# A change to a kernel

A Trainium2 kernel in raw Bass. Each change is traced through the code before it is run; then its result is given, and at the end why.

## The inputs

From the reference program:

~~~python
kernel_name = 'mk_macaron_d1_jaxref_r8_01b902'
~~~

The reference program's inputs, by name, type and shape:

~~~text
L0_attn_x: float32 [1, 1024, 256]
L0_attn_ln1_g: float32 [256]
L0_attn_ln1_b: float32 [256]
L0_attn_ln2_g: float32 [256]
L0_attn_ln2_b: float32 [256]
L0_attn_tm_g: float32 [256]
L0_attn_tm_b: float32 [256]
L0_attn_time_decay: float32 [256]
L0_attn_time_first: float32 [256]
L0_attn_Wk: float32 [256, 256]
L0_attn_Wv: float32 [256, 256]
L0_attn_Wr: float32 [256, 256]
L0_attn_Wo: float32 [256, 256]
L0_attn_bo: float32 [256]
L0_attn_cm_g: float32 [256]
L0_attn_cm_b: float32 [256]
L0_attn_Wck: float32 [256, 1024]
L0_attn_Wcv: float32 [1024, 256]
L0_attn_Wcr: float32 [256, 256]
L0_ffn_norm1_w: float32 [256]
L0_ffn_norm2_w: float32 [256]
L0_ffn_wq: float32 [256, 2048]
L0_ffn_wk: float32 [256, 512]
L0_ffn_wv: float32 [256, 512]
L0_ffn_wo: float32 [2048, 256]
L0_ffn_gate_w: float32 [256, 8]
L0_ffn_w1: float32 [8, 256, 512]
L0_ffn_w3: float32 [8, 256, 512]
L0_ffn_w2: float32 [8, 512, 256]
~~~

## The kernel

This version passes the check below. Parts that the changes do not touch are left out, as marked.

~~~python
from contextlib import ExitStack
import numpy as np
import concourse.bass as bass
from concourse import mybir
F32 = mybir.dt.float32
F32R = mybir.dt.float32r
BF16 = mybir.dt.bfloat16
I32 = mybir.dt.int32
U32 = mybir.dt.uint32
ALU = mybir.AluOpType
ACT = mybir.ActivationFunctionType
AX = mybir.AxisListType
P = 128
T, D = 1024, 256
NT, DC = T // P, D // P
HEADS, KVH, HD = 16, 4, 128
REP = HEADS // KVH
# ... lines 18 to 21 left out
RI = 1024
IC = RI // P
HALF = 512
SCALE = float(1.0 / np.sqrt(HD))
# ... lines 26 to 33 left out
def group_order(more):
    steps = {}
    def add(engine, step, us, place, *before):
        steps[step] = (engine, us, place + DUE.get(step[0], 0.0), [x for x in before if x in steps])
# ... lines 38 to 41 left out
    add("Pool", ("wo_split", 0, 0), 4.4, 0)
    for i in range(NT + (EARLY if more else 0)):
# ... lines 44 to 65 left out
        for k in range(2):
            add("PE", ("out", i, k), 0.64, i + 1.3 + 0.2 * k, ("attn_low", i, 0), ("added", i, k - 1), ("out", i - 1, 1),
                ("wo_split", 0, 0))
            add("DVE", ("added", i, k), 0.95 if more or not k else 1.4, i + 1.3 + 0.2 * k, ("out", i, k), ("added", i, k - 1), ("added", i - 1, 1))
    for n, (w, k, at) in enumerate(blocks):
        before = [(what, *blocks[n - 1][:2]) for what in ("project", "crossed", "straight", "rotated")] if n else [None] * 4
# ... lines 72 to 90 left out
    for step, before in later:
# ... lines 92 to 97 left out
        for step, (engine, us, at, before) in steps.items():
# ... lines 99 to 111 left out
        engine, us, _, _ = steps[step]
# ... lines 113 to 123 left out
    found, n, last = {}, 0, [None, None]
# ... lines 125 to 145 left out
def constants():
    inv = (1.0 / THETA ** (np.arange(0, HD, 2, dtype=np.float32) / np.float32(HD))).astype(np.float32)
# ... lines 148 to 153 left out
    before = (r[:, None] < r[None, :]).astype(np.float32)
# ... lines 155 to 167 left out
def macaron(nc, a, out, scratch):
    xs_dram, ys_dram, xsave_dram = scratch
    with ExitStack() as ctx:
        def sb(name, shape, dt=F32, c=ctx):
            return c.enter_context(nc.sbuf_tensor(name, shape, dt))
        def sem(name):
            return ctx.enter_context(nc.semaphore(name))
        ps = ctx.enter_context(nc.psum_tensor("ps", [P, 8, 512], F32))
# ... lines 176 to 185 left out
        with ExitStack() as phase:
            sb("x_place_too", [P, NT, D], c=phase)
            kT_low0 = sb("kT_low0", [P, IC // 2, HALF], F32R, c=phase)
            kT_high = sb("kT_high", [P, IC, HALF], F32R, c=phase)
        probs = sb("probs", [P, 2, REP, T])
# ... lines 191 to 200 left out
        small = sb("small", [P, C_ALL])
        cols = sb("cols", [P, 2, 8])
        gate = sb("gate", [P, DC, E])
        stats = sb("stats", [P, NT, 6])
        meanvar = sb("meanvar", [P, NT, 2])
        mean = sb("mean", [P, NT])
        var = sb("var", [P, 2, NT])
        std = sb("std", [P, 2, NT])
        rstd = sb("rstd", [P, 2, NT])
        negmax = sb("negmax", [P, 8])
        rowsum = sb("rowsum", [P, 4 * REP])
# ... lines 212 to 221 stand in the diff
            queriesT = sb("queriesT", [P, 2, REP, T], F32R, c=phase)
            straight = sb("straight", [P, 2, HALF], c=phase)
# ... lines 224 to 229 stand in the diff
            w3 = experts[:, :, DC * F:2 * DC * F].rearrange("p e (c n) -> p e c n", c=DC)
            w2 = experts[:, :, 2 * DC * F:].rearrange("p e (c n) -> p e c n", c=FC)
            logits = sb("logits", [P, NT, E], c=phase)
            work = sb("work", [P, NT, E], c=phase)
            pick = sb("pick", [P, 2, NT, E], c=phase)
            both = sb("both", [P, NT, E], BF16, c=phase)
            top = sb("top", [P, 2, NT], c=phase)
            key = sb("key", [P, NT], c=phase)
            wts = sb("wts", [P, 2, NT], c=phase)
            count = sb("count", [P, E], c=phase)
            cube = sb("cube", [P, NS, E], c=phase)
            tiles = sb("tiles", [P, E], c=phase)
            first = sb("first", [P, E], c=phase)
            slotf = sb("slotf", [P, 2, NT], c=phase)
            slot = sb("slot", [P, 2, NT], U32, c=phase)
            ownerf = sb("ownerf", [P, NS], c=phase)
            owner = sb("owner", [P, NS], I32, c=phase)
            with ExitStack() as tiles_phase:
# ... lines 248 to 253 stand in the diff
            Wck = sb("Wck", [P, DC, RI], c=phase)
# ... lines 255 to 261 stand in the diff
            decay = sb("decay", [P, HALF], c=phase)
            vsum = sb("vsum", [P, 4], c=phase)
            vmix = sb("vmix", [P, 2], c=phase)
            vwide = sb("vwide", [P, DC, P], c=phase)
            u = sb("u", [P, D], c=phase)
            rg = sb("rg", [P, 2, HALF], c=phase)
            ck_parts = sb("ck_parts", [P, 2, DC, RI], F32R, c=phase)
            cv_parts = sb("cv_parts", [P, 2, IC, D], F32R, c=phase)
            cr_parts = sb("cr_parts", [P, 2, DC, D], F32R, c=phase)
            xT_parts = sb("xT_parts", [P, 2, DC, 1 + T], F32R, c=phase)
        relu = mixT[:].rearrange("p c (k n) -> p (c k) n", k=2)
        crossed4 = flat[:, 0:NT * D].rearrange("p (k n) -> p k n", k=4)
# ... lines 274 to 277 left out
        S = {}
        for name in (
            "square_in consts_in experts_in x_in cols_in zeros_set zeros_out qkv_in wo_in rwkv_in left_in saved x_back stored "
            "h_ready owner_ready dve_step consts_ready var_ready std_ready y_ready turned xT_ready "
            "w_split wo_split projected_qk projected_v cross_ready straight_ready rotated qk_ready v_high v_low "
# ... lines 283 to 288 left out
            "mix_ready v_done decay_done decay_used vw_ready u_done u_ready r_done r_ready r_used ck_done ck_relu ck_sq "
            "rows_in shift_ready gained scaled biased kT_high kT_ready ck_split ck_split_low xT_high xT_low "
            "cv_done cv_sig cv_used x_final out_ready"
        ).split():
# ... lines 293 to 299 left out
        xsave = xsave_dram.rearrange("(t p) d -> p t d", p=P)
        xs_tiles = xs_dram.rearrange("(n p) d -> p n d", p=P)
        ys_tiles = ys_dram.rearrange("(n p) d -> p n d", p=P)
        wq_d = a["L0_ffn_wq"].rearrange("(c p) (g n) -> p c g n", p=P, g=KVH)
        wk_d = a["L0_ffn_wk"].rearrange("(c p) (g n) -> p c g n", p=P, g=KVH)
        wv_d = a["L0_ffn_wv"].rearrange("(c p) (g n) -> p c g n", p=P, g=KVH)
        wo_d = a["L0_ffn_wo"].rearrange("(g r p) d -> p g r d", p=P, g=KVH)
# ... lines 307 to 314 left out
        class Group:
            def __init__(self, f, g, order):
                self.gg = f * KVH + g
                self.users, _ = slot_users(order)
                self.first = first = order is FIRST
                self.qk0 = 10 * KVH * f + (0 if first else 6 + 10 * g)
# ... lines 321 to 324 left out
                self.v0 = 2 * (KVH * f + (0 if first else g + 1))
# ... lines 326 to 334 left out
        def qk_place(what, k):
            if what == "k":
                return REP * HD, k, keysT[:, :, k * HALF:(k + 1) * HALF]
            half = int(what[1])
            return k * HD, half, queriesT[:, :, k, half * HALF:(half + 1) * HALF]
        block = ctx.enter_context(nc.Block())
        @block.sync
        def _(sp):
            sp.dma_start(x, x_dram).then_inc(S["x_in"], 16)
            sp.dma_start(square[:], a["c_square"].rearrange("p (k n) -> p k n", k=3)).then_inc(S["square_in"], 16)
            def load_constants():
                for n, name in enumerate(("L0_ffn_norm1_w", "L0_ffn_norm2_w", "L0_attn_tm_g", "L0_attn_tm_b",
                                          "L0_attn_cm_g", "L0_attn_cm_b", "L0_attn_time_first", "L0_attn_time_decay")):
                    with nc.allow_non_contiguous_dma(reason="256 single features"):
                        sp.dma_start(cols[:, :, n], column(name)).then_inc(S["cols_in"], 16)
                sp.dma_start(rope[:], a["c_rope"].rearrange("p (k t) -> p k t", k=2)).then_inc(S["consts_in"], 16)
                sp.dma_start(small[:], a["c_small"]).then_inc(S["consts_in"], 16)
                sp.dma_start(gate[:], chunks("L0_ffn_gate_w")).then_inc(S["consts_in"], 16)
            def load_expert(e):
                sp.dma_start(w1[:, e], a["L0_ffn_w1"][e].rearrange("(c p) n -> p c n", p=P)).then_inc(S["experts_in"], 16)
                sp.dma_start(w3[:, e], a["L0_ffn_w3"][e].rearrange("(c p) n -> p c n", p=P)).then_inc(S["experts_in"], 16)
                sp.dma_start(w2[:, e], a["L0_ffn_w2"][e].rearrange("(c p) n -> p c n", p=P)).then_inc(S["experts_in"], 16)
            def attention_weights(f):
                def load(g, first=False):
                    gg = f * KVH + g
                    sp.dma_start(w_in[:, :, 0:REP * HD], wq_d[:, :, bass.ds(g, 1), :]).then_inc(S["qkv_in"], 16)
                    sp.dma_start(w_in[:, :, REP * HD:REP * HD + HD], wk_d[:, :, bass.ds(g, 1), :]).then_inc(S["qkv_in"], 16)
                    sp.dma_start(w_in[:, :, REP * HD + HD:], wv_d[:, :, bass.ds(g, 1), :]).then_inc(S["qkv_in"], 16)
# ... lines 363 to 372 stand in the diff
                    load(g)
            def load_xs(k, par):
                sp.dma_start(xs[:, par, :], xs_tiles[:, bass.ds(2 * k + par, 1), :]).then_inc(xs_in[par], 16)
            def store_ys(f, k, par):
                sp.wait_ge(S["ys_ready"], NS * f + 2 * k + par + 1)
                sp.dma_start(ys_tiles[:, bass.ds(2 * k + par, 1), :], ys[:, par, :]).then_inc(ys_out[par], 16)
            def moe(f):
                sp.wait_ge(S["out_ps"], 2 * NT * KVH * (f + 1))
                sp.wait_ge(S["squared"], NT * (f + 1))
                for e in range(RES, E):
                    load_expert(e)
                sp.wait_ge(S["scattered"], 16 * 16 * (f + 1))
                for par in range(2):
                    load_xs(0, par)
                sp.dma_start(x, x_dram if f == 0 else xsave).then_inc(S["x_back"], 16)
                sp.wait_ge(S["xs_turned"], NS * f + 1)
                load_xs(1, 0)
                with sp.Fori(0, (NS - 3) // 2) as k:
                    sp.wait_ge(S["xs_turned"], NS * f + 2 * k + 2)
                    load_xs(k + 1, 1)
                    store_ys(f, k, 0)
                    sp.wait_ge(S["xs_turned"], NS * f + 2 * k + 3)
# ... lines 395 to 398 left out
                store_ys(f, k, 1)
                store_ys(f, k + 1, 0)
                if f == 0:
                    sp.wait_ge(gathered[NT - 1], 32)
                    for n, name in enumerate(("ln1_g", "ln1_b", "ln2_g", "ln2_b", "bo")):
                        sp.dma_start(rows[:, n, :], a["L0_attn_" + name].rearrange("(a d) -> a d", a=1)
                                     .broadcast_to([P, D])).then_inc(S["rows_in"], 16)
                    for tile, src in ((Wv, "L0_attn_Wv"), (Wr, "L0_attn_Wr"), (Wo, "L0_attn_Wo"),
                                      (Wck, "L0_attn_Wck"), (Wcv, "L0_attn_Wcv"), (Wcr, "L0_attn_Wcr")):
                        sp.dma_start(tile[:], chunks(src)).then_inc(S["rwkv_in"], 16)
            attention_weights(0)
# ... lines 410 to 417 stand in the diff
            for t in range(NT):
                sp.wait_ge(S["out_ready"], t + 1)
                sp.dma_start(out_dram[:, t, :], x[:, t, :]).then_inc(S["stored"], 16)
            sp.wait_ge(S["stored"], 16 * NT)
            for par in range(2):
                sp.wait_ge(ys_out[par], 16 * 2 * PAR[par])
        @block.gpsimd
        def _(pool):
            pool.memset(back, 0.0).then_inc(S["zeros_set"], 1)
            pool.wait_ge(S["zeros_set"], 1)
            pool.wait_ge(S["x_in"], 16)
            pool.wait_ge(S["wo_in"], 16)
# ... lines 430 to 433 left out
            def split(g_n, dst, src, arrived, need, signal):
                pool.wait_ge(S[arrived], need * (g_n + 1))
                one = ones[:, 0:1].rearrange("p (a b) -> p a b", a=1).broadcast_to([P, src.shape[1], src.shape[2]])
                pool.tensor_tensor(dst[:, 0], src, one, ALU.mult).then_inc(S[signal], 1)
                pool.wait_ge(S[signal], 2 * g_n + 1)
                pool.tensor_tensor(dst[:, 1], src, dst[:, 0].bitcast(F32), ALU.subtract).then_inc(S[signal], 1)
            def group(f, g, order):
                grp = Group(f, g, order)
                for what, i, k in order["Pool"]:
                    if what == "wo_split":
                        continue
                    if what == "w_split":
                        pool.wait_ge(S["projected_qk"], grp.qk_n(("q1", REP - 1)) + 1)
                        split(grp.gg + 1, w_qkv, w_in[:], "qkv_in", 48, "w_split")
# ... lines 448 to 458 left out
                    if what == "times_sines":
                        pool.tensor_tensor(across, across, rope[:, 1, half * HALF:(half + 1) * HALF], ALU.mult
                                           ).then_inc(S["sines_in"], 1)
                        continue
                    r = n - len(_first) * (f + 1)
                    pool.tensor_tensor(across, across, rope[:, 1, half * HALF:(half + 1) * HALF], ALU.mult
                                       ).then_inc(S["rotated"], 1)
                    pool.wait_ge(S["rotated"], 3 * r + 1)
                    pool.wait_ge(S["straight_ready"], n + 1)
                    pool.tensor_tensor(dst[:, 0], direct, across, ALU.add).then_inc(S["rotated"], 1)
                    pool.wait_ge(S["rotated"], 3 * r + 2)
                    pool.tensor_tensor(direct, direct, across, ALU.add).then_inc(S["rotated"], 1)
                    pool.wait_ge(S["rotated"], 3 * r + 3)
                    pool.tensor_tensor(dst[:, 1], direct, dst[:, 0].bitcast(F32), ALU.subtract).then_inc(S["qk_ready"], 1)
# ... lines 473 to 483 stand in the diff
            def split_w2(f, tau, par):
                e = pool.value_load(owner[0:1, bass.ds(tau, 1)], min_val=0, max_val=E - 1)
                pool.wait_ge(S["w2_high"], NS * f + tau + 1)
                pool.tensor_tensor(parts2[:, par, 1], experts[:, bass.ds(e, 1), 2 * DC * F:], parts2[:, par, 0].bitcast(F32),
                                   ALU.subtract).then_inc(S["w2_low"], 1)
            def moe(f):
                pool.wait_ge(S["routed"], f + 1)
                if f == 0:
                    pool.wait_ge(S["zeros_out"], 32)
                for t in range(NT):
                    for k in range(TOPK):
# ... lines 495 to 514 left out
            def rwkv():
                pool.wait_ge(S["rows_in"], 16 * 5)
                add_bias(1)
                for n, (parts, weights) in enumerate(((ck_parts, Wck), (cv_parts, Wcv), (cr_parts, Wcr))):
                    pool.wait_ge(S["ck_split"], n + 1)
                    pool.tensor_tensor(parts[:, 1], weights[:], parts[:, 0].bitcast(F32), ALU.subtract
                                       ).then_inc(S["ck_split_low"], 1)
                add_bias(3)
                pool.wait_ge(S["xT_high"], 1)
                pool.tensor_tensor(xT_parts[:, 1, :, 0:1], xT[:, :, 0:1], xT_parts[:, 0, :, 0:1].bitcast(F32), ALU.subtract
                                   ).then_inc(S["xT_low"], 1)
                for t in range(NT):
                    place = slice(1 + t * P, 1 + (t + 1) * P)
# ... lines 528 to 533 stand in the diff
            attention(1)
            moe(1)
        @block.scalar
        def _(act):
            n_std = [0]
            def sqrt(k=1):
                n_std[0] += 1
                act.wait_ge(S["var_ready"], n_std[0])
                act.activation(std[:, 0:k, :], var[:, 0:k, :], ACT.Sqrt).then_inc(S["std_ready"], 1)
            def group(f, g, order):
                grp = Group(f, g, order)
                gg = grp.gg
                for what, i, k in order["ACT"]:
# ... lines 547 to 570 left out
                        m, r = (i % 2) * REP + k, (i % 4) * REP + k
                        if order is FIRST and (f, i, k) == (0, 1, 0):
                            act.wait_ge(S["zeros_out"], 32)
                        act.wait_ge(S["max_ready"], n + 1)
                        act.activation(probs[:, i % 2, k, 0:w],
                                       ps[:, 2 * slot_n:2 * slot_n + 2, :].rearrange("p b n -> p (b n)")[:, 0:w], ACT.Exp,
                                       bias=negmax[:, m:m + 1], accum_out=rowsum[:, r:r + 1]).then_inc(S["exp_done"], 1)
                    if what == "high":
                        m = turns_before(i) + k
                        act.wait_ge(S["turn_done"], TURNS * gg + m + 1)
                        act.activation(probsT[:, m % 3, 0, :], ps[:, 4 + m % 2, :], ACT.Copy).then_inc(S["probsT_high"], 1)
# ... lines 582 to 590 stand in the diff
                if f == 0:
                    act.wait_ge(S["cols_in"], 16 * 8)
                for t in range(NT):
                    act.wait_ge(S["turned"], NT * TURN_OF[f] + t + 1)
                    for c in range(DC):
                        last = act.activation(tokT[:, 0, c, t * P:(t + 1) * P], ps[:, 4 + t % 4, c * P:(c + 1) * P],
                                              ACT.Copy, scale=cols[:, c, N1:N1 + 1])
                    last.then_inc(S["tokT_high"], 1)
                group(f, 0, FIRST)
                with act.Fori(0, KVH - 1) as g:
                    group(f, g, ORDERS[True])
                group(f, KVH - 1, ORDERS[False])
            def expert(tau):
                return act.value_load(owner[0:1, bass.ds(tau, 1)], min_val=0, max_val=E - 1)
            def split_up(f, tau, par):
                e = expert(tau)
                if not isinstance(tau, int) or tau >= 2:
                    act.wait_ge(S["up_done"], NS * f + tau - 1)
                for k in range(2):
                    block = slice(k * DC * F, (k + 1) * DC * F)
                    act.activation(parts13[:, par, 0, block], experts[:, bass.ds(e, 1), block], ACT.Copy
                                   ).then_inc(S["w13_high"], 1)
# ... lines 613 to 661 left out
            def rwkv():
# ... lines 663 to 667 left out
                for n in range(4):
                    th, hc = divmod(n, 2)
                    if n:
                        act.wait_ge(S["decay_used"], n)
                    act.activation(decay[:], leftv[:, th * HALF:(th + 1) * HALF], ACT.Exp,
                                   scale=cols[:, hc, TD:TD + 1]).then_inc(S["decay_done"], 1)
                    if n < 3:
                        parts, weights = ((ck_parts, Wck), (cv_parts, Wcv), (cr_parts, Wcr))[n]
                        act.activation(parts[:, 0], weights[:], ACT.Copy).then_inc(S["ck_split"], 1)
                for n in range(NT // 2):
                    act.wait_ge(S["r_done"], n + 1)
                    if n >= 2:
                        act.wait_ge(S["r_used"], n - 1)
                    act.activation(rg[:, n % 2, :], ps[:, 4 + n % 2, :], ACT.Sigmoid).then_inc(S["r_ready"], 1)
                sqrt()
                for t in range(NT):
                    act.wait_ge(S["gained"], t + 1)
                    act.activation(y[:, t, :], y[:, t, :], ACT.Copy, scale=rstd[:, 0, t:t + 1]).then_inc(S["scaled"], 1)
                sqrt()
                second_norm(1)
                act.activation(xT_parts[:, 0, :, 0:1], xT[:, :, 0:1], ACT.Copy).then_inc(S["xT_high"], 1)
                for t in range(NT):
                    place = slice(1 + t * P, 1 + (t + 1) * P)
# ... lines 691 to 696 stand in the diff
                            act.wait_ge(S["ck_done"], n + 1)
                            if n >= 4:
                                act.wait_ge(S["kT_ready"], n - 3)
                            act.activation(relu[:, n % 4, :], ps[:, n % 4, :], ACT.Relu).then_inc(S["ck_relu"], 1)
                        if ic:
                            n -= 1
                            act.wait_ge(S["ck_sq"], n + 1)
                            if th:
                                act.wait_ge(S["cv_done"], 4)
                            act.activation(kT_high[:, ic - 1, :], relu[:, n % 4, :], ACT.Copy).then_inc(S["kT_high"], 1)
                    for t in range(4):
                        n = th * 4 + t
# ... lines 709 to 715 stand in the diff
            rwkv()
            sqrt(2)
            attention(1)
            moe(1)
        @block.vector
        def _(dve):
            steps = [0]
            def link(ins):
                steps[0] += 1
                ins.then_inc(S["dve_step"], 1)
                dve.wait_ge(S["dve_step"], steps[0])
# ... lines 727 to 736 left out
            def normalise(dst, src, row=0, signal=False):
                for t in range(NT):
                    last = dve.tensor_scalar(dst[:, t, :], src[:, t, :], meanvar[:, t, 0:1], rstd[:, row, t:t + 1],
                                             ALU.subtract, ALU.mult)
# ... lines 741 to 744 left out
            def scale_rows(dst, src, row, signal):
                for t in range(NT):
                    last = dve.tensor_scalar(dst[:, t, :], src[:, t, :], rstd[:, row, t:t + 1], None, ALU.mult)
# ... lines 748 to 751 left out
            def two_norms(eps1, eps2):
                link(dve.tensor_scalar(var[:, 0, :], meanvar[:, :, 1], eps1, None, ALU.add))
                link(dve.reciprocal(std[:, 0, :], var[:, 0, :]))
                link(dve.tensor_tensor(var[:, 1, :], meanvar[:, :, 1], std[:, 0, :], ALU.mult))
# ... lines 756 to 760 left out
            def take_turned(gain, bias=None):
                u0 = NT * n_turn[0]
                n_turn[0] += 1
                for t in range(NT):
                    dve.wait_ge(S["turned"], u0 + t + 1)
                    src = ps[:, 4 + t % 4, 0:D].rearrange("p (c n) -> p c n", c=DC)
                    for c in range(DC):
                        dst = xT[:, c, 1 + t * P:1 + (t + 1) * P]
                        g = cols[:, c, gain:gain + 1]
                        if bias is None:
                            last = dve.tensor_scalar(dst, src[:, c, :], g, None, ALU.mult)
                        else:
                            last = dve.tensor_scalar(dst, src[:, c, :], g, cols[:, c, bias:bias + 1], ALU.mult, ALU.add)
# ... lines 774 to 779 left out
            def attention(f):
                if f == 0:
                    for t in range(NT):
                        last = dve.bn_stats(stats[:, t, :], x[:, t, :])
                    link(last)
                aggregate()
                two_norms(EPS, EPS)
                for t in range(NT):
                    dve.tensor_scalar(h[:, t, :], x[:, t, :], meanvar[:, t, 0:1], rstd[:, 0, t:t + 1],
                                      ALU.subtract, ALU.mult).then_inc(S["h_ready"], 1)
                if f == 0:
                    dve.wait_ge(S["cols_in"], 16 * 8)
                    dve.wait_ge(S["consts_in"], 16 * 3)
                u0 = NT * n_turn[0]
                n_turn[0] += 1
                for t in range(NT):
                    dve.wait_ge(S["tokT_high"], NT * f + t + 1)
                    for c in range(DC):
                        place = slice(t * P, (t + 1) * P)
                        last = dve.scalar_tensor_tensor(
                            out=tokT[:, 1, c, place], in0=ps[:, 4 + t % 4, c * P:(c + 1) * P], scalar=cols[:, c, N1:N1 + 1],
                            in1=tokT[:, 0, c, place].bitcast(F32), op0=ALU.mult, op1=ALU.subtract)
                    last.then_inc(S["xT_ready"], 1)
                group(f, 0, FIRST)
                with dve.Fori(0, KVH - 1) as g:
                    group(f, g, ORDERS[True])
                group(f, KVH - 1, ORDERS[False])
                dve.wait_ge(S["out_added"], REP * NT * KVH * (f + 1))
            def group(f, g, order):
                grp = Group(f, g, order)
                gg = grp.gg
                for what, i, k in order["DVE"]:
                    if what == "straight":
# ... lines 813 to 817 left out
                        dve.scalar_tensor_tensor(out=direct, in0=ps[:, 2 * s, :],
                                                 scalar=SCALE if i == "k" else 1.0,
                                                 in1=rope[:, 0, half * HALF:(half + 1) * HALF],
                                                 op0=ALU.mult, op1=ALU.mult).then_inc(S["straight_ready"], 1)
# ... lines 822 to 854 left out
                    if what == "added":
# ... lines 856 to 858 left out
                        for hd in (2 * k, 2 * k + 1):
                            if hd:
                                dve.wait_ge(S["out_added"], REP * (NT * gg + i) + hd)
                            dve.scalar_tensor_tensor(out=h[:, i, :], in0=ps[:, 6 + i % 2, (hd % 2) * D:(hd % 2 + 1) * D],
                                                     scalar=rowinv[:, m + hd:m + hd + 1], in1=h[:, i, :],
                                                     op0=ALU.mult, op1=ALU.add).then_inc(S["out_added"], 1)
                        if k == 1 and order is ORDERS[False]:
                            dve.wait_ge(S["out_added"], REP * (NT * gg + i + 1))
                            dve.scalar_tensor_tensor(out=w_in[:, 0, 0:D], in0=h[:, i, :], scalar=1.0 / D, in1=h[:, i, :],
                                                     op0=ALU.mult, op1=ALU.mult, accum_out=var[:, 1, i:i + 1]
                                                     ).then_inc(S["squared"], 1)
            def route(f):
# ... lines 871 to 874 left out
                for k in range(TOPK):
                    src = logits if k == 0 else work
                    if k == 1:
                        link(dve.scalar_tensor_tensor(out=work[:], in0=pick[:, 0], scalar=-BIG, in1=logits[:],
                                                      op0=ALU.mult, op1=ALU.add))
                    link(dve.tensor_reduce(top[:, k, :], src[:], AX.X, ALU.max))
                    link(dve.tensor_tensor(pick[:, k], src[:], bc(top[:, k, :]), ALU.is_equal))
                    link(dve.tensor_tensor(pick[:, k], pick[:, k], keys, ALU.mult))
# ... lines 883 to 889 left out
                link(dve.tensor_tensor(wts[:, 1, :], key[:], wts[:, 0, :], ALU.mult))
# ... lines 891 to 896 left out
                link(dve.tensor_tensor(sq, tiles[:].rearrange("p (o e) -> p o e", o=1).broadcast_to([P, E, E]),
                                       small[:, C_BEFORE:C_BEFORE + E * E].rearrange("p (e k) -> p e k", e=E), ALU.mult))
                link(dve.tensor_reduce(first[:], sq, AX.X, ALU.add))
                link(dve.tensor_scalar(count[:], first[:], float(P), None, ALU.mult))
                link(dve.tensor_tensor(work[:], ps[:, 1, 0:NT * E].rearrange("p (t e) -> p t e", t=NT),
                                       count[:].rearrange("p (o e) -> p o e", o=1).broadcast_to([P, NT, E]), ALU.add))
                for k in range(TOPK):
                    link(dve.tensor_tensor(pick[:, k], pick[:, k], work[:], ALU.mult))
# ... lines 905 to 913 left out
            def split_up(f, tau, par, e):
                for k in range(2):
                    block = slice(k * DC * F, (k + 1) * DC * F)
# ... lines 917 to 919 left out
            def take_xs(f, tau, par):
                dve.wait_ge(S["xsT_high"], NS * f + tau + 1)
                for c in range(DC):
                    last = dve.scalar_tensor_tensor(
                        out=xsT[:, par, 1, c, :], in0=ps[:, 4 + par, c * P:(c + 1) * P], scalar=cols[:, c, N2:N2 + 1],
                        in1=xsT[:, par, 0, c, :].bitcast(F32), op0=ALU.mult, op1=ALU.subtract)
                last.then_inc(S["xsT_ready"], 1)
            def gate_hid(f, tau, par):
                dve.wait_ge(S["silu_done"], NS * f + tau + 1)
                dve.tensor_tensor(hid[:, par, :], gated[:, par, :], ps[:, 2 * par + 1, :], ALU.mult).then_inc(S["hid_ready"], 1)
# ... lines 930 to 938 left out
            def moe(f):
# ... lines 940 to 973 left out
                for t in range(NT):
                    dve.wait_ge(gathered[t], 32 * (f + 1))
                    for k in range(TOPK):
                        link(dve.scalar_tensor_tensor(out=h[:, t, :], in0=back[:, k, t, :], scalar=wts[:, k, t:t + 1],
                                                      in1=h[:, t, :], op0=ALU.mult, op1=ALU.add))
                    last = dve.scalar_tensor_tensor(out=x[:, t, :], in0=h[:, t, :], scalar=0.5, in1=x[:, t, :],
                                                    op0=ALU.mult, op1=ALU.add)
# ... lines 981 to 987 left out
            def shift():
                dve.scalar_tensor_tensor(out=mean[:], in0=meanvar[:, :, 0], scalar=-1.0, in1=rstd[:, 0, :],
                                         op0=ALU.mult, op1=ALU.mult).then_inc(S["shift_ready"], 1)
# ... lines 991 to 1001 left out
            def rwkv():
# ... lines 1003 to 1006 left out
                def first_gain(t):
                    dve.scalar_tensor_tensor(out=y[:, t, :], in0=h[:, t, :], scalar=rstd[:, 1, t:t + 1], in1=rows[:, 0, :],
                                             op0=ALU.mult, op1=ALU.mult).then_inc(S["scaled"], 1)
                biased_moments(0, first_gain)
                take_turned(TMG, TMB)
                link(dve.tensor_scalar(vmix[:], cols[:, :, TF], -1.0, 1.0, ALU.mult, ALU.add))
                for c in range(DC):
                    link(dve.tensor_scalar(mixT[:, c, :], xT[:, c, 0:T], vmix[:, c:c + 1], None, ALU.mult))
                    dve.scalar_tensor_tensor(out=mixT[:, c, :], in0=xT[:, c, 1:1 + T], scalar=cols[:, c, TF:TF + 1],
                                             in1=mixT[:, c, :], op0=ALU.mult, op1=ALU.add).then_inc(S["mix_ready"], 1)
                for n in range(4):
                    th, hc = divmod(n, 2)
                    dve.wait_ge(S["v_done"], n + 1)
                    dve.wait_ge(S["decay_done"], n + 1)
                    dve.tensor_tensor_reduce(out=decay[:], in0=ps[:, n, :], in1=decay[:], scale=1.0, scalar=0.0,
                                             op0=ALU.mult, op1=ALU.add, accum_out=vsum[:, 2 * hc + th:2 * hc + th + 1]
# ... lines 1023 to 1026 left out
                for c in range(DC):
                    dve.tensor_scalar(vwide[:, c, :], ones[:], vmix[:, c:c + 1], None, ALU.mult).then_inc(S["vw_ready"], 1)
                dve.wait_ge(S["u_done"], 1)
                link(dve.tensor_tensor(u[:], ps[:, 0, 0:D], rows[:, 4, :], ALU.add))
                wide = u[:].rearrange("p (o d) -> p o d", o=1).broadcast_to([P, 2, D])
                for n in range(NT // 2):
                    dve.wait_ge(S["r_ready"], n + 1)
                    r2 = rg[:, n % 2, :].rearrange("p (k d) -> p k d", k=2)
                    link(dve.tensor_tensor(r2, r2, wide, ALU.mult))
# ... lines 1036 to 1042 left out
                def second_gain(t):
                    dve.scalar_tensor_tensor(out=y[:, t, :], in0=h[:, t, :], scalar=meanvar[:, t, 0:1], in1=rows[:, 2, :],
                                             op0=ALU.subtract, op1=ALU.mult).then_inc(S["gained"], 1)
                biased_moments(1, second_gain)
                take_turned(CMG, CMB)
                for th in range(2):
                    for ic in range(IC + 1):
                        n = th * IC + ic
                        if ic < IC:
                            dve.wait_ge(S["ck_relu"], n + 1)
                            dve.tensor_tensor(relu[:, n % 4, :], relu[:, n % 4, :], relu[:, n % 4, :], ALU.mult
                                              ).then_inc(S["ck_sq"], 1)
                        if ic:
                            n -= 1
                            low = (kT_low0, kT_low1)[(ic - 1) // 4][:, (ic - 1) % 4, :]
                            dve.wait_ge(S["kT_high"], n + 1)
                            dve.tensor_tensor(low, relu[:, n % 4, :], kT_high[:, ic - 1, :].bitcast(F32), ALU.subtract
                                              ).then_inc(S["kT_ready"], 1)
# ... lines 1061 to 1067 stand in the diff
                        last = dve.bn_stats(stats[:, n, :], x[:, n, :])
                link(last)
                dve.sem_inc(S["x_final"], 1)
            attention(0)
            moe(0)
            rwkv()
            attention(1)
            moe(1)
        @block.tensor
        def _(pe):
            n_turn = [0]
# ... lines 1079 to 1093 left out
            def attention(f):
                turn_tokens()
                pe.wait_ge(S["xT_ready"], NT * n_turn[0])
                group(f, 0, FIRST)
                with pe.Fori(0, KVH - 1) as g:
                    group(f, g, ORDERS[True])
                group(f, KVH - 1, ORDERS[False])
            def products(dst, lhsT, rhs, start, stop):
                pe.matmul(dst, lhsT[0], rhs[0], start=start, stop=False)
                pe.matmul(dst, lhsT[1], rhs[0], start=False, stop=False)
                return pe.matmul(dst, lhsT[0], rhs[1], start=False, stop=stop)
            def parts(tensor, *index):
                index += (slice(None),) * (len(tensor.shape) - 2 - len(index))
                return [tensor[(slice(None), part) + index] for part in range(2)]
            def group(f, g, order):
                grp = Group(f, g, order)
                gg = grp.gg
                every = slice(None)
                for step in order["PE"]:
# ... lines 1113 to 1124 left out
                    if what == "project" and i == "v":
                        if k == 0:
                            pe.wait_ge(S["w_split"], 2 * (gg + (2 if order is not FIRST else 1)))
                        for t in range(4 * k, 4 * k + 4):
                            dst = ps[:, 2 * s, (t % 4) * HD:(t % 4 + 1) * HD]
                            for c in range(DC):
                                last = products(dst, parts(tokT, c, slice(t * P, (t + 1) * P)),
                                                parts(w_qkv, c, slice(REP * HD + HD, None)), c == 0, c == DC - 1)
                        last.then_inc(S["projected_v"], 1)
                    elif what == "project":
                        pe.wait_ge(S["w_split"], 2 * (gg + (1 if i == "q1" or order is FIRST else 2)))
                        col, half, _ = qk_place(i, k)
                        for c in range(DC):
                            last = products(ps[:, 2 * s, :], parts(w_qkv, c, slice(col, col + HD)),
                                            parts(tokT, c, slice(half * HALF, (half + 1) * HALF)), c == 0, c == DC - 1)
                        last.then_inc(S["projected_qk"], 1)
                    if what == "scores":
# ... lines 1142 to 1147 left out
                        q = parts(queriesT, k, slice(i * P, (i + 1) * P))
                        for b in range(i // 4 + 1):
                            n1 = min(512, w - 512 * b)
                            last = products(ps[:, 2 * s + b, 0:n1], q, parts(keysT, slice(512 * b, 512 * b + n1)),
# ... lines 1152 to 1165 left out
                    if what == "values":
# ... lines 1167 to 1173 left out
                        last = products(ps[:, 6 + i % 2, :], parts(values, k, every), [probsT[:, m % 3, 0], probsT[:, m % 3, 1]],
# ... lines 1175 to 1177 left out
                    if what == "out":
                        if k == 0:
                            if i == 0:
                                pe.wait_ge(S["wo_split"], 2 * (gg + 1))
# ... lines 1182 to 1184 left out
                        for hd in (2 * k, 2 * k + 1):
                            last = products(ps[:, 6 + i % 2, (hd % 2) * D:(hd % 2 + 1) * D],
                                            [attnT[:, i % 2, part, hd * P:(hd + 1) * P] for part in range(2)],
                                            parts(w_o, hd, every), True, True)
# ... lines 1189 to 1194 left out
            def up(f, tau, par):
                pe.wait_ge(S["xsT_ready"], NS * f + tau + 1)
                for k in range(2):
                    pe.wait_ge(S["w13_low"], 2 * (NS * f + tau) + k + 1)
                    for c in range(DC):
                        block = slice((k * DC + c) * F, (k * DC + c + 1) * F)
                        last = products(ps[:, 2 * par + k, :], [xsT[:, par, part, c, :] for part in range(2)],
# ... lines 1202 to 1208 left out
            def down(f, tau, par):
# ... lines 1210 to 1213 left out
                for c in range(FC):
                    last = products(ps[:, 7, 0:D], [hidT[:, par, part, c * P:(c + 1) * P] for part in range(2)],
# ... lines 1216 to 1258 left out
            def rwkv():
                turn_tokens()
                pe.wait_ge(S["rwkv_in"], 16 * 6)
                for n in range(4):
                    th, hc = divmod(n, 2)
                    if hc == 0:
                        pe.wait_ge(S["xT_ready"], NT * n_turn[0] - 4 * (1 - th))
                    for c in range(DC):
                        last = pe.matmul(ps[:, n, :], Wv[:, c, hc * P:(hc + 1) * P], xT[:, c, 1 + th * HALF:1 + (th + 1) * HALF],
# ... lines 1268 to 1270 left out
                for n in range(NT // 2):
                    if n >= 2:
                        pe.wait_ge(S["r_ready"], n - 1)
                    for k in range(2):
                        t = 2 * n + k
                        for c in range(DC):
                            last = pe.matmul(ps[:, 4 + n % 2, k * D:(k + 1) * D], mixT[:, c, t * P:(t + 1) * P], Wr[:, c, :],
                                             start=(c == 0), stop=(c == DC - 1))
                    last.then_inc(S["r_done"], 1)
                    if n == 1:
                        pe.wait_ge(S["vw_ready"], 2)
                        for c in range(DC):
                            last = pe.matmul(ps[:, 0, 0:D], vwide[:, c, :], Wo[:, c, :], start=(c == 0), stop=(c == DC - 1))
                        last.then_inc(S["u_done"], 1)
# ... lines 1285 to 1291 stand in the diff
                    pe.wait_ge(S["xT_low"], 1 + 4 * (th + 1))
                    for ic in range(IC):
                        n = th * IC + ic
                        if n >= 4:
                            pe.wait_ge(S["ck_relu"], n - 3)
                        for c in range(DC):
                            last = products(ps[:, n % 4, :], parts(ck_parts, c, slice(ic * P, (ic + 1) * P)),
# ... lines 1299 to 1313 stand in the diff
            moe(0)
            rwkv()
            attention(1)
            moe(1)
_INS = ["L0_attn_x", "L0_attn_ln1_g", "L0_attn_ln1_b", "L0_attn_ln2_g", "L0_attn_ln2_b", "L0_attn_tm_g",
        "L0_attn_tm_b", "L0_attn_time_decay", "L0_attn_time_first", "L0_attn_Wv", "L0_attn_Wr", "L0_attn_Wo",
        "L0_attn_bo", "L0_attn_cm_g", "L0_attn_cm_b", "L0_attn_Wck", "L0_attn_Wcv", "L0_attn_Wcr",
        "L0_ffn_norm1_w", "L0_ffn_norm2_w", "L0_ffn_wq", "L0_ffn_wk", "L0_ffn_wv", "L0_ffn_wo",
        "L0_ffn_gate_w", "L0_ffn_w1", "L0_ffn_w3", "L0_ffn_w2"]
def kernel(**inputs):
    import concourse.bacc as _bacc
# ... lines 1325 to 1340 left out
~~~

## The check

Each version is built for the chip and then run in the instruction-level simulator with its race detector on. The run must end, and the outputs must be finite and agree with the reference within bounds. A version can fail by a data race, a semaphore race, a deadlock, NaN or inf, wrong values, a read of memory that it has not written, or a refusal by the build. The simulator fills memory that was never written with NaN and refuses most reads of bytes that still belong to an earlier tile.

## Change 1, to the kernel above

~~~diff
--- before.py
+++ after.py
@@ -212,10 +212,6 @@
         rowinv = sb("rowinv", [P, 4 * REP])
         with ExitStack() as phase:
             sb("resident", [P, RES, 3 * DC * F], c=phase)
-            w_in = sb("w_in", [P, DC, REP * HD + 2 * HD], c=phase)
-            w_qkv = sb("w_qkv", [P, 2, DC, REP * HD + 2 * HD], F32R, c=phase)
-            wo_in = sb("wo_in", [P, REP, D], c=phase)
-            w_o = sb("w_o", [P, 2, REP, D], F32R, c=phase)
             tokT = sb("tokT", [P, 2, DC, T], F32R, c=phase)
             keysT = sb("keysT", [P, 2, T], F32R, c=phase)
             values = sb("values", [P, 2, NT, HD], F32R, c=phase)
@@ -224,6 +220,10 @@
             crossed = sb("crossed", [P, 2, HALF], c=phase)
             probsT = sb("probsT", [P, 3, 2, REP * P], F32R, c=phase)
             attnT = sb("attnT", [P, 2, 2, REP * P], F32R, c=phase)
+            w_in = sb("w_in", [P, DC, REP * HD + 2 * HD], c=phase)
+            w_qkv = sb("w_qkv", [P, 2, DC, REP * HD + 2 * HD], F32R, c=phase)
+            wo_in = sb("wo_in", [P, REP, D], c=phase)
+            w_o = sb("w_o", [P, 2, REP, D], F32R, c=phase)
         with ExitStack() as phase:
             experts = sb("experts", [P, E, 3 * DC * F], c=phase)
             w1 = experts[:, :, 0:DC * F].rearrange("p e (c n) -> p e c n", c=DC)
@@ -248,6 +248,7 @@
                 parts13 = sb("parts13", [P, 2, 2, 2 * DC * F], F32R, c=tiles_phase)
                 parts2 = sb("parts2", [P, 2, 2, FC * D], F32R, c=tiles_phase)
             xT = sb("xT", [P, DC, 1 + T], c=phase)
+            kT_low1 = sb("kT_low1", [P, IC // 2, HALF], F32R, c=phase)
             Wv = sb("Wv", [P, DC, D], c=phase)
             Wr = sb("Wr", [P, DC, D], c=phase)
             Wo = sb("Wo", [P, DC, D], c=phase)
@@ -255,7 +256,6 @@
             Wcv = sb("Wcv", [P, IC, D], c=phase)
             Wcr = sb("Wcr", [P, DC, D], c=phase)
             rows = sb("rows", [P, 5, D], c=phase)
-            kT_low1 = sb("kT_low1", [P, IC // 2, HALF], F32R, c=phase)
         with ExitStack() as phase:
             sb("resident_too", [P, RES, 3 * DC * F], c=phase)
             mixT = sb("mixT", [P, DC, T], c=phase)
@@ -363,10 +363,17 @@
                     if first:
                         load_constants()
                     sp.dma_start(wo_in[:], wo_d[:, bass.ds(g, 1), :, :]).then_inc(S["wo_in"], 16)
-                load(0, f == 0)
                 if f == 0:
+                    load(0, True)
                     for e in range(RES):
                         load_expert(e)
+                else:
+                    sp.wait_ge(S["ck_split_low"], 3)
+                    sp.wait_ge(S["r_done"], NT // 2)
+                    sp.wait_ge(S["u_done"], 1)
+                    load(0)
+                    sp.wait_ge(S["x_final"], 1)
+                    sp.dma_start(xsave, x).then_inc(S["saved"], 16)
                 with sp.Fori(1, KVH) as g:
                     sp.wait_ge(S["w_split"], 2 * (f * KVH + g))
                     sp.wait_ge(S["wo_split"], 2 * (f * KVH + g))
@@ -410,8 +417,6 @@
             moe(0)
             sp.wait_ge(S["turned"], 3 * NT)
             sp.dma_start(leftv, a["c_left"]).then_inc(S["left_in"], 16)
-            sp.wait_ge(S["x_final"], 1)
-            sp.dma_start(xsave, x).then_inc(S["saved"], 16)
             attention_weights(1)
             sp.wait_ge(S["saved"], 16)
             moe(1)
@@ -473,11 +478,15 @@
                 if order is ORDERS[True]:
                     pool.wait_ge(S["out_ps"], 2 * NT * (grp.gg + 1))
                     split(grp.gg + 1, w_o, wo_in[:], "wo_in", 16, "wo_split")
-            def attention(f):
+            def first_weights(f):
                 pool.wait_ge(S["w_split"], 2 * KVH * f + 1)
                 pool.tensor_tensor(w_qkv[:, 1], w_in[:], w_qkv[:, 0].bitcast(F32), ALU.subtract).then_inc(S["w_split"], 1)
+            def attention(f):
+                if f == 0:
+                    first_weights(f)
                 group(f, 0, FIRST)
-                split(f * KVH, w_o, wo_in[:], "wo_in", 16, "wo_split")
+                if f == 0:
+                    split(f * KVH, w_o, wo_in[:], "wo_in", 16, "wo_split")
                 with pool.Fori(0, KVH - 1) as g:
                     group(f, g, ORDERS[True])
                 group(f, KVH - 1, ORDERS[False])
@@ -528,6 +537,8 @@
                     pool.wait_ge(S["xT_high"], t + 2)
                     pool.tensor_tensor(xT_parts[:, 1, :, place], xT[:, :, place], xT_parts[:, 0, :, place].bitcast(F32),
                                        ALU.subtract).then_inc(S["xT_low"], 1)
+                first_weights(1)
+                split(KVH, w_o, wo_in[:], "wo_in", 16, "wo_split")
             attention(0)
             moe(0)
             rwkv()
@@ -582,9 +593,12 @@
                     if what == "attn_high":
                         act.wait_ge(S["pv_done"], NT * gg + i + 1)
                         act.activation(attnT[:, i % 2, 0, :], ps[:, 6 + i % 2, :], ACT.Copy).then_inc(S["attnT_high"], 1)
-            def attention(f):
+            def first_weights(f):
                 act.wait_ge(S["qkv_in"], 48 * (KVH * f + 1))
                 act.activation(w_qkv[:, 0], w_in[:], ACT.Copy).then_inc(S["w_split"], 1)
+            def attention(f):
+                if f == 0:
+                    first_weights(f)
                 for t in range(NT):
                     act.wait_ge(S["h_ready"], NT * f + t + 1)
                     act.activation(y[:, t, :], h[:, t, :], ACT.Copy, scale=rstd[:, 1, t:t + 1]).then_inc(S["y_ready"], 1)
@@ -691,6 +705,8 @@
                     act.wait_ge(S["xT_ready"], 3 * NT + t + 1)
                     act.activation(xT_parts[:, 0, :, place], xT[:, :, place], ACT.Copy).then_inc(S["xT_high"], 1)
                 for th in range(2):
+                    if th:
+                        first_weights(1)
                     for ic in range(IC + 1):
                         n = th * IC + ic
                         if ic < IC:
@@ -709,7 +725,7 @@
                         act.wait_ge(S["cv_done"], n + 1)
                         if n >= 2:
                             act.wait_ge(S["cv_used"], n - 1)
-                        act.activation(rg[:, n % 2, 0:D], ps[:, 4 + n % 2, D:2 * D], ACT.Sigmoid).then_inc(S["cv_sig"], 1)
+                        act.activation(rg[:, n % 2, 0:D], ps[:, 4 + n % 4, D:2 * D], ACT.Sigmoid).then_inc(S["cv_sig"], 1)
             sqrt(2)
             attention(0)
             moe(0)
@@ -1061,7 +1077,7 @@
                     for t in range(4):
                         n = th * 4 + t
                         dve.wait_ge(S["cv_sig"], n + 1)
-                        link(dve.tensor_tensor(rg[:, n % 2, D:2 * D], rg[:, n % 2, 0:D], ps[:, 4 + n % 2, 0:D], ALU.mult))
+                        link(dve.tensor_tensor(rg[:, n % 2, D:2 * D], rg[:, n % 2, 0:D], ps[:, 4 + n % 4, 0:D], ALU.mult))
                         link(dve.tensor_tensor(h[:, n, :], h[:, n, :], rg[:, n % 2, D:2 * D], ALU.add))
                         dve.tensor_tensor(x[:, n, :], x[:, n, :], h[:, n, :], ALU.add).then_inc(S["cv_used"], 1)
                         dve.wait_ge(S["cv_used"], n + 1)
@@ -1285,7 +1301,7 @@
                 turn_tokens()
                 def receptance(n):
                     for c in range(DC):
-                        products(ps[:, 4 + n % 2, D:2 * D], parts(xT_parts, c, slice(1 + n * P, 1 + (n + 1) * P)),
+                        products(ps[:, 4 + n % 4, D:2 * D], parts(xT_parts, c, slice(1 + n * P, 1 + (n + 1) * P)),
                                  parts(cr_parts, c), c == 0, c == DC - 1)
                 pe.wait_ge(S["ck_split_low"], 3)
                 for th in range(2):
@@ -1299,15 +1315,15 @@
                                             parts(xT_parts, c, slice(th * HALF, (th + 1) * HALF)), c == 0, c == DC - 1)
                         last.then_inc(S["ck_done"], 1)
                     for t in range(4):
+                        if th:
+                            pe.wait_ge(S["cv_used"], t + 1)
+                        receptance(th * 4 + t)
+                    pe.wait_ge(S["kT_ready"], IC * (th + 1))
+                    for t in range(4):
                         n = th * 4 + t
-                        if n >= 2:
-                            pe.wait_ge(S["cv_used"], n - 1)
-                        receptance(n)
-                        if t == 0:
-                            pe.wait_ge(S["kT_ready"], IC * (th + 1))
                         for ic in range(IC):
                             place = slice(t * P, (t + 1) * P)
-                            last = products(ps[:, 4 + n % 2, 0:D], [kT_high[:, ic, place], (kT_low0, kT_low1)[ic // 4][:, ic % 4, place]],
+                            last = products(ps[:, 4 + n % 4, 0:D], [kT_high[:, ic, place], (kT_low0, kT_low1)[ic // 4][:, ic % 4, place]],
                                             parts(cv_parts, ic), ic == 0, ic == IC - 1)
                         last.then_inc(S["cv_done"], 1)
             attention(0)
~~~

### Trace

1. Hunks in order.
- Attention overlay: `w_in`, `w_qkv`, `wo_in`, `w_o` move from just after `resident` to the end, after `attnT`.
- Expert overlay: `kT_low1` moves from after `rows` to between `xT` and `Wv`.
- SP: the f=1 `load(0)` is now issued after waits on `ck_split_low` 3, `r_done` 4 and `u_done` 1. `xsave` moves behind it.
- Pool: `first_weights(1)` and `split(KVH, w_o, ...)` move to the end of `rwkv`.
- ACT: `first_weights(1)` moves to the start of th=1 in the channel mix.
- ACT, DVE, PE: `ps` banks `4 + n % 2` become `4 + n % 4`. PE runs four `receptance` calls before the four value products, with waits on `cv_used` t+1 only for th=1.

2. Sizes in the attention overlay, with R the bytes of `resident`. tokT 16384, keysT 8192, values 8192, queriesT 32768, straight 4096, crossed 4096, probsT 12288, attnT 8192: sum 94208. Then w_in 6144, w_qkv 12288, wo_in 4096, w_o 8192, 30720 in all. The overlay's total does not change, nor does that of the expert overlay, so no space is added.

3. Does the early load hit the live tensors of the third overlay? mixT 8192, decay 2048, vsum and vmix small, vwide 1024, u 1024, rg 4096, ck_parts 16384, cv_parts 16384, cr_parts 4096, xT_parts 16400: about R+69712. w_in starts at R+94208. Closed.

4. Does it hit xT, kT_low1 or rows in the second overlay? F is 512, since `gate_hid` fills a bank; one expert is 12288 bytes. E and RES are in lines left out. With E=8, experts end at 98304; the routing tensors add about 2464 (NS near 23). xT runs 100768 to about 108992, kT_low1 to 117184, Wv 119232, Wr 121280, Wo 123328, Wck 131520, Wcv 139712, Wcr 141760, rows 146880. With RES=2, w_in is 118784–124928, w_qkv to 137216, wo_in to 141312, w_o to 149504. kT_low1 and xT stay clear. w_in touches Wv, Wr, Wo, Wck; wo_in touches Wcv and Wcr; only w_o touches rows. A larger RES moves the weights up, still clear of kT_low1. RES=1 would collide, but the printed lines do not fix it. The placement of kT_low1 below Wv matches RES=2.

5. Are the readers of Wv to Wcr finished before the DMAs? Wck, Wcv, Wcr are read by ACT (`ck_split`) and then Pool, whose third `ck_split_low` follows all. Wr is covered by `r_done` 4 and Wo by `u_done`. Wv is read by the v products; `u_done` follows `vw_ready`, which DVE signals after waiting `v_done` 4, and the Trainium skill says matmuls complete in program order. Closed.

6. Who still reads rows when `w_o` is written? DVE uses rows 0, 4 and 2 before `take_turned(CMG, CMB)`. Pool's `add_bias(3)` is earlier on Pool. Pool reaches the split only after `xT_high` 9, which needs ACT past `xT_ready` 3*NT+8, which DVE signals after those reads. Pool's own read-then-write is ordered by the same chain, since DVE waits for `biased` 16 before `take_turned(CMG, CMB)`. Closed.

7. Counts. `qkv_in` after f=0 is 4*48=192; ACT waits 48*5=240, all of the three new DMAs, and no further one is in flight because g=1 waits for `w_split` 10. `w_split` is 8 after f=0; ACT makes 9, Pool waits 2*4+1=9 and makes 10. `wo_in` waits 16*5=80; `wo_split` goes 9, 10 with an inner wait of 9. PE at gg=4 waits 10 for each. SP at g=1 waits 10 and 10. The `split` in `attention` is guarded by f == 0, so nothing is counted twice.

8. Can the new ACT wait deadlock? SP waits `turned` 24, then `ck_split_low` 3, `r_done` 4, `u_done` 1: all before the channel mix, and none needs ACT at th=1. SP's `x_final` wait comes after the load is issued. Pool waits for ACT's 9 only after all its `xT_low` work, so PE's wait for 9 `xT_low` is met. Closed.

9. Banks at th=0. `turn_tokens` used 4–7 for t=4..7 and PE waits only `xT_low` 5 before the ck products. Can receptance(0..3) overwrite a turned tile not yet read by DVE? Before reaching it, PE at n=4 waits `ck_relu` 1. ACT issues that relu only after the whole `xT_high` loop, whose last wait is `xT_ready` 3*NT+8, so DVE has read all four banks. Closed by `pe.wait_ge(S["ck_relu"], n - 3)`.

10. Accumulation within a bank. Receptance writes columns D:2D, stops; later the value product begins at 0:D with start=True. The skill says `first_mm` clears bits over the whole bank but not data. Receptance is finished by then, so its values stay. Within cv, no other start touches that bank. Closed.

11. Banks at th=1. t=0: receptance(4) to bank 4 waits `cv_used` 1; DVE makes it after the linked read of bank 4, which follows `cv_sig` 1 from ACT's read. t=3: bank 7 waits 4. During cv for n, ACT and DVE touch bank 4+n%4 only after `cv_done` n+1, while PE is in another bank. ck uses 0–3. At n=8 `ck_relu` 5 frees bank 0. No collision.

12. Progress at th=1. PE at n=12 waits `ck_relu` 9; ACT gets there after four `cv_sig` and `first_weights(1)`. ACT's n=3 waits `cv_used` 2, from DVE, which waits `cv_sig` 2. PE had already issued all th=0 cv products. `kT_ready` 16 comes from DVE, and ACT's kT_high overwrite waits `cv_done` 4. No cycle. receptance(3) reads tokens of t=3, covered by `xT_low` 5.

13. New overlaps of moved attention tensors. probsT now lies over logits and the other routing tensors; DVE writes those after `out_added` is complete, hence after PE's values reads. tokT lies over mixT and part of rg: ACT writes tokT after `turned`, behind `h_ready`, behind DVE's last rg read. keysT and queriesT lie over ck_parts, cv_parts and xT_parts, written only after PE's later projections. w_in, which takes the `squared` scratch, now lies under parts13; the expert number in `owner` comes from DVE's routing, after that scratch write. The `owner_ready` waits are in lines left out, but the read of `owner` already needs them. The expert loads still wait `out_ps`.

14. xsave. x is read by SP's DMA while attention(1) only reads x; x is rewritten by `x_back`, after `wait_ge(S["saved"], 16)`. Closed.

15. No fault found. The riskiest new access is the DMA into w_in and wo_in during rwkv, over Wv to Wcr: `sp.wait_ge(S["ck_split_low"], 3)` with `r_done` and `u_done` closes it. The remaining doubt is the unseen RES and E and the exact offsets; wo_in clears rows by 448 bytes in the estimate. Forecast: the version passes.

Verdict before the run: it passes the check (chance of passing: 85 in 100).

### Result

The version failed with a data race.

~~~text
RaceCondition: Single-core race (core 0)
WRITE(probs) without proper synchronization with prior op READ(probs) that updates saved to 16, but this WRITE only waited on saved >= 0. The prior op is SDMA packets on HWDGE queue of SP (qSPDynamicHW) engines 0,1,2,3,4,5,6,7,8,9,10,11,12,13,14,15 (#116 on engine 0).
Prior Instruction I-205 :  SP DMACopy wait:S[x_final]>=1 out=[dt.float32@xsave_dram_set:[[256, 128], [32768, 8], [1, 256]]] in=[dt.float32@probs_set:[[8192, 128], [256, 8], [1, 256]]] queue=qSPDynamicHW mode=Copy oob_is_err=True cce_op=AluOpType.bypass single_packet=False ant_dge_precooked=True  update:S[saved]+=16
Current Instruction I-2635 : ACT Activation wait:S[projected_qk]>=41 out=[dt.float32@probs_set:[[8192, 64], [1, 512]]] in=[dt.float32@ps_set+262144:[[4096, 64], [1, 512]], 0, 0.08838834764831843, 0] func=ActivationFunctionType.Copy 
~~~

## Trying a fix

The SP's `sp.dma_start(xsave, x)`, which adds 16 to `saved`, may still be reading when ACT's copy, which waits only for `projected_qk` 41, writes `probs`. Its 64-partition, 512-column output and scale 0.0883 match a key block of the first group put into `crossed4`; `flat` is likely a view of `probs`, with `x` in its first 2048 columns. Step 14 is wrong that attention(1) only reads `x`. Before the change the save stood ahead of `load(0)` on the same rings, so ACT's `qkv_in` wait also put the save's reads behind it. The change issues `load(0)` first, and that order is gone. Keeping the early load requires a `saved` wait before attention(1) reuses those bytes. ACT needs it before its first group; DVE writes products there, likely also into `flat`, so it gets the same wait. Pool consumes the results of both.

~~~diff
--- before.py
+++ after.py
@@ -611,4 +611,6 @@
                                               ACT.Copy, scale=cols[:, c, N1:N1 + 1])
                     last.then_inc(S["tokT_high"], 1)
+                if f == 1:
+                    act.wait_ge(S["saved"], 16)
                 group(f, 0, FIRST)
                 with act.Fori(0, KVH - 1) as g:
@@ -817,4 +819,6 @@
                             in1=tokT[:, 0, c, place].bitcast(F32), op0=ALU.mult, op1=ALU.subtract)
                     last.then_inc(S["xT_ready"], 1)
+                if f == 1:
+                    dve.wait_ge(S["saved"], 16)
                 group(f, 0, FIRST)
                 with dve.Fori(0, KVH - 1) as g:
~~~

`saved` receives one increment of 16, after `x_final`, which DVE signals before attention(1). Neither wait can therefore block its own producer, and both cover the whole read of `x` before any product or probability replaces it. No space or other count changes. The remaining risk is a second fault behind this one: an overlay offset that depends on the unseen RES and E, or another access that relied on the old order of the weight loads. Chance of passing: 83 in 100.

The patched version passed the check.

The run confirms that the two waits close the reported race and end without deadlock; the patched version was not run on a chip. ACT's wait cures the fault. DVE's rests on a guess at left-out lines that it writes into `flat`, so the second may be more order than needed. The early `load(0)` stays.

## Why change 1 failed

Within one ring a later packet's write comes after an earlier packet's read, so a wait on a DMA queued behind the save, likely spread over the same engines, protected `x`. Only that queue place did.

A chip has the same gap: a late save would store overwritten `x`, which `x_back` reloads. The norms and turns in between probably leave time, but nothing guarantees it (not run).

The trace in hindsight. Step 14 went wrong: "x is read by SP's DMA while attention(1) only reads x". It assumed `x` has memory of its own. The printed code points the other way: `sb("x_place_too", [P, NT, D], c=phase)` stands in a phase that closes right before `probs = sb("probs", [P, 2, REP, T])`, and `crossed4 = flat[:, 0:NT * D]` has exactly the size of `x`. `xsave` and `x_back` hint at the same: `x` is destroyed in between.

Step 7 counted `qkv_in` to 240 but never asked what that wait had also ordered while the save stood in front of the load. Step 13 listed moved overlaps and skipped this unmoved one.

Step 15's "No fault found" falls with step 14.

To carry over. When a DMA is moved behind others on its queue, find each consumer whose wait on those others had also covered the moved DMA's reads, and check who next overwrites its source, including tensors that share its address.
